# A change to a kernel

A Trainium2 kernel in Tile for eight cores. Each change is traced through the code before it is run; then its result is given, and at the end why.

## The inputs

From the reference program:

~~~python
kernel_name = 'mk_xattn_ffn_d1_seqx_r4_6c2756'
~~~

The reference program's inputs, by name, type and shape, before any split over the cores:

~~~text
x: bfloat16 [8, 256, 256]
ctx_1024: bfloat16 [8, 256, 256]
L0_xattn_wq: bfloat16 [256, 256]
L0_xattn_bq: bfloat16 [256]
L0_xattn_wk: bfloat16 [256, 256]
L0_xattn_bk: bfloat16 [256]
L0_xattn_wv: bfloat16 [256, 256]
L0_xattn_bv: bfloat16 [256]
L0_ffn_wqkv: bfloat16 [2, 256, 1536]
L0_ffn_q_scale: bfloat16 [2, 64]
L0_ffn_k_scale: bfloat16 [2, 64]
L0_ffn_wo: bfloat16 [2, 512, 256]
L0_ffn_ln_g: bfloat16 [2, 256]
L0_ffn_ln_b: bfloat16 [2, 256]
L0_ffn_w1: bfloat16 [2, 256, 1364]
L0_ffn_b1: bfloat16 [2, 1364]
L0_ffn_w2: bfloat16 [2, 682, 256]
L0_ffn_b2: bfloat16 [2, 256]
~~~

## The kernel

This version passes the check below.

~~~python
import numpy as np
import ml_dtypes
import concourse.bass as bass
import concourse.tile as tile
from concourse import mybir
BF = mybir.dt.bfloat16
F32 = mybir.dt.float32
ALU = mybir.AluOpType
ACTF = mybir.ActivationFunctionType
AX = mybir.AxisListType
NEG = -1e30
HID = 682
def input_shard_spec():
    core = ("core_a", "core_b", "hbm")
    return {"x": (core, None, None), "ctx_1024": (core, None, None)}
def _consts():
    bf = ml_dtypes.bfloat16
    p = np.arange(128)
    parts = {}
    parts["ident"] = np.eye(128)
    pm = np.zeros((128, 2))
    pm[:, 0] = (p // 16) % 2 == 0
    pm[:, 1] = (p // 16) % 2 == 1
    parts["pmask"] = pm
    sel32 = np.zeros((128, 16))
    for g in range(4):
        for h in range(16):
            sel32[32 * g + h, h] = -1.0
    sel64 = np.zeros((128, 8))
    for g in range(2):
        for h in range(8):
            sel64[64 * g + h, h] = -1.0
    parts["sel32"] = sel32
    parts["sel64"] = sel64
    parts["m_up"] = np.where(p[None, :] >= p[:, None], 0.0, NEG)
    parts["m_lo"] = np.where(p[None, :] <= p[:, None], 0.0, NEG)
    half = np.arange(0, 64, 2, dtype=np.float64)
    inv = 1.0 / 10000.0 ** (half / 64)
    t = np.arange(256, dtype=np.float64)
    fr = t[:, None] * inv[None, :]
    fr = np.concatenate([fr, fr], -1)
    base = (half + 0.4 * 64) / (1.4 * 64)
    power = (t - 128) / 64.0
    sc = base[None, :] ** power[:, None]
    sc = np.concatenate([sc, sc], -1)
    sgn = np.where(np.arange(64) < 32, 1.0, -1.0)[None, :]
    cos, sin = np.cos(fr), np.sin(fr) * sgn
    tabs = np.stack([cos * sc * 8.0, sin * sc * 8.0, cos / sc, sin / sc], 1)
    parts["tabs"] = tabs.reshape(2, 128, 256).transpose(1, 0, 2).reshape(128, 512)
    offs, o = {}, 0
    for k, v in parts.items():
        offs[k] = (o, o + v.shape[1])
        o += v.shape[1]
    packed = np.concatenate(list(parts.values()), axis=1).astype(bf)
    return packed, offs
SCHED = (
    "0000a00b00111100000000000011110101010101010101010101010101010101010101010101010101010101010101010101"
    "0101010101010101010101010101010101010101010101010101010101010101010101010101010101010101010101010101"
    "01010101010101010101010101010101010101f"
)
SCHED_END = (
    "11111111111111111111"
)
def kernel(tc, ins, outs):
    nc = tc.nc
    out = outs[0]
    packed, offs = _consts()
    d_packed = nc.inline_tensor(packed, name="c_packed")
    with (
        tc.tile_pool(name="const", bufs=1) as cp,
        tc.tile_pool(name="work", bufs=1) as wp,
        tc.tile_pool(name="stat", bufs=4) as sp,
        tc.tile_pool(name="big", bufs=1, space=bass.MemoryType.PSUM) as pb,
        tc.tile_pool(name="small", bufs=1, space=bass.MemoryType.PSUM) as ps,
    ):
        def big(t, shape, dt=F32):
            return pb.tile(shape, dt, tag=f"big{t}", name=f"big{t}")
        def small(t, slot, shape, dt=F32):
            return ps.tile(shape, dt, tag=f"s{slot}{t}", name=f"s{slot}{t}")
        def order(later, earlier):
            tc.add_manual_dep(later.ins, earlier.ins.name, mybir.DependencyInfo(mybir.DependencyClass.NoSync, mybir.DependencyReason.DATA), reason="order")
        state = {"last": None, "set": None}
        def act(o, i, f, any_set=False, **kw):
            if any_set:
                return nc.scalar.activation(o, i, f, **kw)
            want = "gelu_and_others" if f == ACTF.Gelu else "natural_log_exp_and_others"
            if state["set"] != want:
                ld = nc.scalar.preload_act_table_set(want)
                for prev in state["last"] or ():
                    order(ld, prev)
                state["set"], state["ld"], state["last"] = want, ld, []
            ins_ = nc.scalar.activation(o, i, f, **kw)
            order(ins_, state["ld"])
            state["last"].append(ins_)
            return ins_
        x_sb = cp.tile([128, 2, 256], BF, name="x_sb")
        ctx_sb = cp.tile([128, 2, 256], BF, name="ctx_sb")
        ncol = packed.shape[1]
        cpk = cp.tile([128, ncol], BF, name="cpk")
        K = {k: cpk[:, a:b] for k, (a, b) in offs.items()}
        ident = K["ident"]
        def one(r, n=128):
            return ident[:, r:r + 1].broadcast_to([128, n])
        wq = cp.tile([128, 2, 256], BF, name="wq")
        wk = cp.tile([128, 2, 256], BF, name="wk")
        wv = cp.tile([128, 2, 256], BF, name="wv")
        rows = cp.tile([128, 256], BF, name="rows")
        srow = cp.tile([128, 128], BF, name="srow")
        bk_r = cp.tile([128, 256], BF, name="bk_r")
        bq_r = cp.tile([128, 256], BF, name="bq_r")
        bv_r = cp.tile([128, 256], BF, name="bv_r")
        vrow = cp.tile([128, 128], BF, name="vrow")
        b1row = cp.tile([128, 2, 1536], BF, name="b1row")
        onec = cp.tile([128, 1], BF, name="onec")
        nc.vector.memset(onec[:], 1.0)
        junk = cp.tile([128, 512], BF, name="junk")
        nc.vector.memset(junk[:], 0.0)
        nc.vector.memset(bk_r[:], 0.0)
        nc.gpsimd.memset(bv_r[:], 0.0)
        nc.gpsimd.memset(bq_r[:], 0.0)
        lnb = cp.tile([128, 1], F32, name="lnb")
        nc.vector.memset(lnb[:], 16.0 * float(np.log(2.0)))
        mhalf = cp.tile([128, 16], F32, name="mhalf")
        nc.vector.memset(mhalf[:], -0.5)
        nc.vector.memset(rows[:], 0.0)
        nc.vector.memset(srow[:], 0.0)
        nc.vector.memset(vrow[:], 0.0)
        nc.vector.memset(b1row[:], 0.0)
        def wload(e, t, src):
            e.dma_start(out=t, in_=src.rearrange("(k p) n -> p k n", p=128))
        c0 = offs["pmask"][1]
        nc.sync.dma_start(out=x_sb[:], in_=ins["x"][0].rearrange("(t p) d -> p t d", p=128))
        nc.scalar.dma_start(out=ctx_sb[:], in_=ins["ctx_1024"][0].rearrange("(t p) d -> p t d", p=128))
        nc.sync.dma_start(out=cpk[:, 0:c0], in_=d_packed[:, 0:c0])
        wload(nc.scalar, wk[:], ins["L0_xattn_wk"][:, :])
        nc.sync.dma_start(out=bk_r[0:1, :], in_=ins["L0_xattn_bk"][:].unsqueeze(0))
        wload(nc.scalar, wv[:], ins["L0_xattn_wv"][:, :])
        nc.sync.dma_start(out=bv_r[0:1, :], in_=ins["L0_xattn_bv"][:].unsqueeze(0))
        wload(nc.sync, wq[:], ins["L0_xattn_wq"][:, :])
        nc.sync.dma_start(out=bq_r[0:1, :], in_=ins["L0_xattn_bq"][:].unsqueeze(0))
        W = []
        for l in range(2):
            w = {}
            w["qkv"] = cp.tile([128, 2, 1536], BF, name=f"wqkv{l}")
            w["wo"] = cp.tile([128, 4, 256], BF, name=f"wo{l}")
            w["w1"] = cp.tile([128, 2, 1536], BF, name=f"w1{l}")
            w["w2"] = cp.tile([128, 6, 256], BF, name=f"w2{l}")
            nc.gpsimd.memset(w["w1"][:, :, 1364:1536], 0.0)
            nc.gpsimd.memset(w["w2"][:, 5, :], 0.0)
            W.append(w)
        for l in range(2):
            w = W[l]
            if l == 0:
                nc.sync.dma_start(out=srow[0:1, :], in_=ins["L0_ffn_q_scale"][:, :].flatten().unsqueeze(0))
                nc.sync.dma_start(out=srow[1:2, :], in_=ins["L0_ffn_k_scale"][:, :].flatten().unsqueeze(0))
                nc.sync.dma_start(out=cpk[:, c0:ncol], in_=d_packed[:, c0:ncol])
                nc.sync.dma_start(out=vrow[0:4, :], in_=ins["L0_ffn_ln_g"][:, :].rearrange("l (c p) -> (l c) p", p=128))
                nc.sync.dma_start(out=vrow[4:8, :], in_=ins["L0_ffn_ln_b"][:, :].rearrange("l (c p) -> (l c) p", p=128))
                nc.sync.dma_start(out=b1row[0:1, :, 0:1364], in_=ins["L0_ffn_b1"][:, :].unsqueeze(0))
                nc.sync.dma_start(out=rows[0:2, :], in_=ins["L0_ffn_b2"][:, :])
            wload(nc.sync, w["qkv"][:], ins["L0_ffn_wqkv"][l])
            wload(nc.sync, w["wo"][:], ins["L0_ffn_wo"][l])
            wload(nc.sync, w["w1"][:, :, 0:1364], ins["L0_ffn_w1"][l])
            wload(nc.sync, w["w2"][:, 0:5, :], ins["L0_ffn_w2"][l][0:640])
            nc.sync.dma_start(out=w["w2"][0:42, 5, :], in_=ins["L0_ffn_w2"][l][640:682])
        def ln_stats(src):
            st = sp.tile([128, 6], F32, name="st")
            ag = sp.tile([128, 2], F32, name="ag")
            rs = sp.tile([128, 1], F32, name="rs")
            nc.vector.bn_stats(st[:], src)
            nc.vector.bn_aggr(ag[:], st[:])
            nc.vector.tensor_scalar(ag[:, 1:2], ag[:, 1:2], 1e-5, None, op0=ALU.add)
            nc.gpsimd.tensor_tensor(rs[:], ag[:, 1:2], mhalf[:, 0:1], op=ALU.pow)
            return ag[:, 0:1], rs[:]
        def ln_apply(dst, src, mu, rs):
            nc.vector.tensor_scalar(dst, src, mu, rs, op0=ALU.subtract, op1=ALU.mult)
        mm = nc.tensor.matmul
        def warm(dst, src, n):
            for _ in range(n):
                mm(dst, src[:, 0:128], src, start=True, stop=True)
        recs = cp.tile([128, 64], F32, name="recs")
        ctxT = wp.tile([128, 2, 256], BF, name="ctxT")
        xnT = wp.tile([128, 2, 256], BF, name="xnT")
        xn = wp.tile([128, 2, 256], BF, name="xn")
        pmf = wp.tile([128, 2], F32, name="pmf")
        kT = wp.tile([128, 2, 2, 256], BF, name="kT")
        qT = wp.tile([128, 2, 256], BF, name="qT")
        vA = wp.tile([128, 2, 16, 17], BF, name="vA")
        nc.gpsimd.memset(vA[:, :, :, 16:17], 1.0)
        vec = wp.tile([128, 8], F32, name="vec")
        def prep_vec():
            pvec = small(1, "A", [128, 128], BF)
            nc.tensor.transpose(pvec[:], vrow[:], ident)
            nc.vector.tensor_copy(vec[:], pvec[:, 0:8])
        E = mybir.EngineType
        x1 = wp.tile([128, 2, 256], F32, name="x1")
        XTs = [wp.tile([128, 2, 258], BF, name=f"XT{l}") for l in range(2)]
        ys = [wp.tile([128, 256], BF, name=f"y{t}") for t in range(2)]
        L = []
        for l in range(2):
            d = {}
            d["oT"] = wp.tile([128, 4, 258], BF, name=f"oT{l}")
            nc.gpsimd.memset(d["oT"][:, :, 0:1], 0.0)
            nc.gpsimd.memset(XTs[l][:, :, 0:1], 0.0)
            d["vB"] = wp.tile([128, 2, 8, 65], BF, name=f"vB{l}")
            nc.gpsimd.memset(d["vB"][:, :, :, 64:65], 1.0)
            d["tb"] = wp.tile([128, 2, 2, 2, 64], BF, name=f"tb{l}")
            d["hat"] = [None, None]
            L.append(d)
        ld = nc.scalar.preload_act_table_set("natural_log_exp_and_others")
        state["set"], state["ld"], state["last"] = "natural_log_exp_and_others", ld, []
        def prep_tab():
            pq_ = small(0, "A", [128, 2, 2, 64])
            for j in range(2):
                mm(pq_[:, j], one(j), srow[:], start=True, stop=True)
            tv = K["tabs"].rearrange("p (t j a d) -> p t j a d", t=2, j=2, a=2)
            for l in range(2):
                for j in range(2):
                    nc.vector.tensor_tensor(L[l]["tb"][:, :, j], tv[:, :, j], pq_[:, j, l, None, None, :].broadcast_to([128, 2, 2, 64]), op=ALU.mult)
        def chain(t, exact=False):
            a, b = 128 * t, 128 * t + 128
            def stat(shape, name, dt=F32):
                return sp.tile(shape, dt, name=f"{name}_{t}")
            def ln(src, dst):
                st, ag, rs = stat([128, 6], "st"), stat([128, 2], "ag"), stat([128, 1], "rs")
                nc.vector.bn_stats(st[:], src)
                yield
                nc.vector.bn_aggr(ag[:], st[:])
                yield
                nc.vector.tensor_scalar(ag[:, 1:2], ag[:, 1:2], 1e-5, None, op0=ALU.add)
                yield
                nc.gpsimd.tensor_tensor(rs[:], ag[:, 1:2], mhalf[:, 0:1], op=ALU.pow)
                yield
                ln_apply(dst, src, ag[:, 0:1], rs[:])
                yield
            if exact:
                mx = stat([128, 16], "mx")
                mxb = stat([128, 4, 32], "mxb", BF)
                nc.vector.memset(mxb[:], 0.0)
                for c in range(2):
                    for gp in range(2):
                        u = big(t, [128, 2, 2, 256])
                        for par in range(2):
                            for gi in range(2):
                                g = 2 * gp + gi
                                sl = slice(32 * g, 32 * g + 32)
                                mm(u[:, gi, par, :], qT[sl, c, a:b], kT[sl, par, c, :], start=True, stop=True)
                        b0 = 8 * c + 4 * gp
                        nc.vector.tensor_reduce(mx[:, b0:b0 + 4], u[:].rearrange("p a b k -> p (a b) k"), axis=AX.X, op=ALU.max)
                nc.vector.tensor_copy(mxb[:, :, 0:16], mx[:, None, :].broadcast_to([128, 4, 16]))
                pm = small(t, "A", [128, 128], BF)
                nc.tensor.transpose(pm[:], mxb[:].rearrange("p a b -> p (a b)"), ident)
                mT = wp.tile([128, 128], BF, name=f"mT{t}")
                nc.vector.tensor_copy(mT[:], pm[:])
            P = wp.tile([128, 2, 2, 2, 2, 2, 128], BF, name=f"P{t}")
            for gp in range(2):
                for kt in range(2):
                    u = big(kt, [128, 2, 2, 2, 128])
                    for c in range(2):
                        for par in range(2):
                            for gi in range(2):
                                g = 2 * gp + gi
                                sl = slice(32 * g, 32 * g + 32)
                                mm(u[:, gi, c, par, :], kT[sl, par, c, 128 * kt:128 * kt + 128], qT[sl, c, a:b], start=True, stop=not exact)
                                if exact:
                                    h = 8 * c + 2 * g + par
                                    mm(u[:, gi, c, par, :], K["sel32"][sl, h:h + 1].broadcast_to([32, 128]), mT[sl, :], start=False, stop=True)
                    yield
                    act(P[:, kt, gp], u[:], ACTF.Exp, scale=0.25)
                    yield
            po = small(t, "A", [128, 16, 32])
            for gg in range(2):
                for c in range(2):
                    for h in range(8 * c + 4 * gg, 8 * c + 4 * gg + 4):
                        g, par = (h % 8) // 2, h % 2
                        for kt in range(2):
                            mm(po[:, h, 0:17], P[:, kt, g // 2, g % 2, c, par, :], vA[:, kt, h, :], start=(kt == 0), stop=(kt == 1))
                yield
            rec = recs[:, 16 * t:16 * t + 16]
            nc.vector.reciprocal(rec, po[:, :, 16])
            yield
            tmp = stat([128, 16, 16], "tmp")
            nc.vector.tensor_tensor(tmp[:], po[:, :, 0:16], rec[:, :, None].broadcast_to([128, 16, 16]), op=ALU.mult)
            yield
            nc.vector.tensor_tensor(x1[:, t, :], tmp[:].rearrange("p h d -> p (h d)"), x_sb[:, t, :], op=ALU.add)
            yield
            Xb = stat([128, 256], "Xb", BF)
            yield from ln(x1[:, t, :], Xb[:])
            pt = small(t, "B", [128, 2, 128], BF)
            for c in range(2):
                nc.tensor.transpose(pt[:, c, :], Xb[:, 128 * c:128 * c + 128], ident)
            yield
            nc.vector.tensor_copy(XTs[0][:, :, 1 + a:1 + b], pt[:])
            yield
            for l in range(2):
                w, d, XT = W[l], L[l], XTs[l]
                oT, vB, tb = d["oT"], d["vB"], d["tb"]
                hs = (XT[:, 0, 1 + a:1 + b], XT[:, 1, a:b])
                u = [small(t, "B", [128, 512]), small(t, "A", [128, 512])]
                pvv = big(t, [128, 512])
                raw = wp.tile([128, 2, 8, 64], BF, name=f"raw{l}{t}")
                sq = wp.tile([128, 16, 64], BF, name=f"sq{l}{t}")
                fl = "p h d -> p (h d)"
                for dst, j in ((u[1], 1), (u[0], 0), (pvv, 2)):
                    for k in range(2):
                        mm(dst[:], hs[k], w["qkv"][:, k, 512 * j:512 * j + 512], start=(k == 0), stop=(k == 1))
                    yield
                    if j == 1:
                        nc.vector.tensor_copy(raw[:, 1].rearrange(fl), u[1][:])
                        yield
                    elif j == 0:
                        nc.scalar.square(sq[:, 0:8].rearrange(fl), u[0][:])
                        yield
                        nc.vector.tensor_tensor(sq[:, 8:16], raw[:, 1], raw[:, 1], op=ALU.mult)
                        yield
                        nc.scalar.copy(raw[:, 0].rearrange(fl), u[0][:])
                        yield
                nc.scalar.copy(vB[:, t, :, 0:64], pvv[:].rearrange("p (h d) -> p h d", d=64))
                yield
                uA = wp.tile([128, 2, 8, 64], BF, name=f"uA{l}{t}")
                uB = wp.tile([128, 2, 8, 64], BF, name=f"uB{l}{t}")
                n2 = stat([128, 16], "n2")
                rn = stat([128, 16, 2], "rn", BF)
                sf = stat([128, 16, 32], "sf", BF)
                def half(e, hf):
                    si, so = slice(32 * hf, 32 * hf + 32), slice(32 - 32 * hf, 64 - 32 * hf)
                    e.tensor_tensor(uB[:, :, :, so], raw[:, :, :, si], tb[:, t, :, 1, None, si].broadcast_to([128, 2, 8, 32]), op=ALU.mult)
                nc.vector.tensor_tensor(sf[:], sq[:, :, 0:32], sq[:, :, 32:64], op=ALU.add)
                yield
                half(nc.gpsimd, 0)
                yield
                nc.vector.tensor_reduce(n2[:], sf[:], axis=AX.X, op=ALU.add)
                yield
                nc.vector.tensor_scalar(n2[:], n2[:], 1e-24, None, op0=ALU.max)
                yield
                act(n2[:], n2[:], ACTF.Ln, scale=float(2.0 ** 32))
                yield
                half(nc.vector, 1)
                yield
                act(rn[:], n2[:, :, None].broadcast_to([128, 16, 2]), ACTF.Exp, scale=-0.5, bias=lnb[:])
                yield
                nc.vector.tensor_tensor(uA[:], raw[:], tb[:, t, :, 0, None, :].broadcast_to([128, 2, 8, 64]), op=ALU.mult)
                yield
                ud = None if exact else big(t, [128, 2, 4, 128])
                def mask(dsts, m):
                    for par in range(2):
                        mm(dsts[par], ident, K[m][:, None, :].broadcast_to([128, 4, 128]), start=True, stop=False)
                if not exact:
                    mask([ud[:, 0], ud[:, 1]], "m_up")
                    yield
                nc.vector.tensor_tensor(uA[:], uA[:], uB[:], op=ALU.add)
                yield
                ht = wp.tile([128, 16, 64], BF, name=f"ht{l}{t}")
                hf_ = ht[:].rearrange("p h d -> p (h d)")
                hat = wp.tile([128, 8, 128], BF, name=f"hat{l}{t}")
                nc.vector.tensor_tensor(ht[:].rearrange("p h (a b) -> p h a b", b=2), uA[:].rearrange("p j h (a b) -> p (j h) a b", b=2), rn[:, :, None, :].broadcast_to([128, 16, 32, 2]), op=ALU.mult)
                yield
                pts = []
                for j in (1, 0):
                    pt = small(t, "AB"[j], [128, 4, 128], BF)
                    pts.append(pt)
                    for c in range(4):
                        nc.tensor.transpose(pt[:, c, :], hf_[:, 512 * j + 128 * c:512 * j + 128 * c + 128], ident)
                    yield
                nc.scalar.copy(hat[:, 4:8], pts[0][:])
                yield
                nc.vector.tensor_copy(hat[:, 0:4], pts[1][:])
                yield
                d["hat"][t] = hat
                if exact:
                    mxs = []
                    for bl in range(t + 1):
                        u = big(t, [128, 2, 4, 128])
                        for par in range(2):
                            mm(u[:, par], ident, K["m_lo" if bl == t else "m_up"][:, None, :].broadcast_to([128, 4, 128]), start=True, stop=False)
                        for c in range(4):
                            for par in range(2):
                                sl = slice(64 * par, 64 * par + 64)
                                mm(u[:, par, c, :], hat[sl, c, :], d["hat"][bl][sl, 4 + c, :], start=False, stop=(c == 3))
                        mx = stat([128, 4, 2], "lmx")
                        nc.vector.tensor_reduce(mx[:].rearrange("p c par -> p par c"), u[:], axis=AX.X, op=ALU.max)
                        mxs.append(mx)
                    if t:
                        nc.vector.tensor_max(mxs[0][:], mxs[0][:], mxs[1][:])
                    mxb = stat([128, 2, 64], "lmxb", BF)
                    nc.vector.memset(mxb[:], 0.0)
                    nc.vector.tensor_copy(mxb[:, :, 0:8], mxs[0][:].rearrange("p c par -> p (c par)")[:, None, :].broadcast_to([128, 2, 8]))
                    pm = small(t, "A", [128, 128], BF)
                    nc.tensor.transpose(pm[:], mxb[:].rearrange("p a b -> p (a b)"), ident)
                    mT = wp.tile([128, 128], BF, name=f"mT{t}")
                    nc.vector.tensor_copy(mT[:], pm[:])
                    ud = big(t, [128, 2, 4, 128])
                    mask([ud[:, 0], ud[:, 1]], "m_up")
                P = wp.tile([128, t + 1, 2, 4, 128], BF, name=f"lP{l}{t}")
                def scores(dsts, bl):
                    kh = d["hat"][bl]
                    for c in range(4):
                        for par in range(2):
                            sl = slice(64 * par, 64 * par + 64)
                            mm(dsts[par][:, c, :], kh[sl, 4 + c, :], hat[sl, c, :], start=False, stop=(c == 3 and not exact))
                            if exact:
                                h = 2 * c + par
                                mm(dsts[par][:, c, :], K["sel64"][sl, h:h + 1].broadcast_to([64, 128]), mT[sl, :], start=False, stop=(c == 3))
                scores([ud[:, 0], ud[:, 1]], t)
                yield
                act(P[:, t], ud[:], ACTF.Exp)
                yield
                if t:
                    us = [small(t, z, [128, 4, 128]) for z in "AB"]
                    mask([us[0][:], us[1][:]], "m_lo")
                    yield
                    scores([us[0][:], us[1][:]], 0)
                    yield
                    for par in range(2):
                        act(P[:, 0, par], us[par][:], ACTF.Exp)
                        yield
                po = big(t, [128, 2, 4, 128])
                bls = (1, 0) if t else (0,)
                for par in range(2):
                    for c in range(4):
                        for bl in bls:
                            mm(po[:, par, c, 0:65], P[:, bl, par, c, :], vB[:, bl, 2 * c + par, :], start=(bl == bls[0]), stop=(bl == 0))
                    yield
                ro = 32 + 16 * l + 8 * t
                rec = recs[:, ro:ro + 8]
                nc.vector.reciprocal(rec, po[:, :, :, 64])
                yield
                o = wp.tile([128, 4, 2, 64], BF, name=f"o{l}{t}")
                nc.vector.tensor_tensor(o[:].rearrange("p c par d -> p par c d"), po[:, :, :, 0:64], rec.rearrange("p (a c) -> p a c", a=2)[:, :, :, None].broadcast_to([128, 2, 4, 64]), op=ALU.mult)
                yield
                pt = small(t, "A", [128, 4, 128], BF)
                for c in range(4):
                    nc.tensor.transpose(pt[:, c, :], o[:, c].rearrange("p a d -> p (a d)"), ident)
                yield
                nc.vector.tensor_copy(oT[:, :, 1 + a:1 + b], pt[:])
                yield
                ph = small(t, "B", [128, 256])
                for hv in range(2):
                    cs = slice(128 * hv, 128 * hv + 128)
                    s0 = 1 if hv == 0 else 0
                    mm(ph[:, cs], XT[:, hv, s0 + a:s0 + b], ident, start=True, stop=False)
                    for k in range(4):
                        mm(ph[:, cs], oT[:, k, s0 + a:s0 + b], w["wo"][:, k, cs], start=False, stop=(k == 3))
                yield
                hn = stat([128, 256], "hn", BF)
                lng = ln(ph[:], hn[:])
                next(lng)
                yield
                pr = small(t, "A", [128, 256])
                if l == 0:
                    px = pr[:].rearrange("p (c q) -> p c q", c=2)
                    for c in range(2):
                        cs = slice(128 * c, 128 * c + 128)
                        mm(px[:, c, :], ident, XT[:, c, 1 + a:1 + b], start=(c == 0), stop=False)
                        mm(px[:, c, :], rows[:, cs], one(0), start=False, stop=False)
                        for k in range(4):
                            mm(px[:, c, :], w["wo"][:, k, cs], oT[:, k, 1 + a:1 + b], start=False, stop=False)
                else:
                    mm(pr[:], one(1), rows[:], start=True, stop=False)
                    for c in range(2):
                        mm(pr[:, 128 * c:128 * c + 128], XT[:, c, 1 + a:1 + b], ident, start=False, stop=False)
                    for k in range(4):
                        mm(pr[:], oT[:, k, 1 + a:1 + b], w["wo"][:, k, :], start=False, stop=False)
                yield
                yield from lng
                hT = wp.tile([128, 2, 128], BF, name=f"hT{l}{t}")
                pts = [small(t, "B", [128, 128], BF), big(t, [128, 128], BF)]
                for c in range(2):
                    nc.tensor.transpose(pts[c][:], hn[:, 128 * c:128 * c + 128], ident)
                yield
                for c in range(2):
                    g_, b_ = vec[:, 2 * l + c:2 * l + c + 1], vec[:, 4 + 2 * l + c:5 + 2 * l + c]
                    if c:
                        act(hT[:, c, :], pts[c][:], ACTF.Identity, scale=g_, bias=b_, any_set=True)
                    else:
                        nc.vector.tensor_scalar(hT[:, c, :], pts[c][:], g_, b_, op0=ALU.mult, op1=ALU.add)
                    yield
                at = wp.tile([128, 6, 128], BF, name=f"at{l}{t}")
                gl = wp.tile([128, 6, 128], BF, name=f"gl{l}{t}")
                ub = big(t, [128, 2, 4, 128])
                uc = small(t, "B", [128, 2, 2, 128])
                for tile_, c0, n in ((ub, 0, 4), (uc, 4, 2)):
                    for j in (1, 0):
                        for i in range(n):
                            col = HID * j + 128 * (c0 + i)
                            for k in range(2):
                                mm(tile_[:, j, i, :], w["w1"][:, k, col:col + 128], hT[:, k, :], start=(k == 0), stop=False)
                            mm(tile_[:, j, i, :], b1row[:, l, col:col + 128], one(0), start=False, stop=True)
                        yield
                        if j == 1:
                            act(gl[:, c0:c0 + n, :], tile_[:, 1, 0:n, :], ACTF.Gelu)
                            yield
                    nc.vector.tensor_tensor(at[:, c0:c0 + n, :], tile_[:, 0, 0:n, :], gl[:, c0:c0 + n, :], op=ALU.mult)
                    yield
                for ks in ((0, 1, 2, 3), (4, 5)):
                    for k in ks:
                        if l == 0:
                            for c in range(2):
                                mm(px[:, c, :], w["w2"][:, k, 128 * c:128 * c + 128], at[:, k, :], start=False, stop=(k == 5 and c == 1))
                        else:
                            mm(pr[:], at[:, k, :], w["w2"][:, k, :], start=False, stop=(k == 5))
                    yield
                if l == 0:
                    nc.scalar.copy(XTs[1][:, :, 1 + a:1 + b], px)
                else:
                    nc.vector.tensor_tensor(ys[t][:], pr[:], x1[:, t, :], op=ALU.add)
                yield
        ch = [chain(0), chain(1)]
        def vproj(pv, t):
            for k in range(2):
                mm(pv[:, t, :], ctxT[:, k, 128 * t:128 * t + 128], wv[:, k, :], start=(k == 0), stop=False)
            mm(pv[:, t, :], one(0), bv_r[:], start=False, stop=True)
        evs = [cp.tile([128, 8, 256], BF, name=f"every{t}") for t in range(2)]
        engs = [nc.sync, nc.scalar]
        ok = cp.tile([128, 64], F32, name="ok")
        okm = cp.tile([128, 1], BF, name="okm")
        okg = cp.tile([1, 1], F32, name="okg")
        fl_my = cp.tile([1, 2], BF, name="fl_my")
        fl_all = cp.tile([1, 8, 2], BF, name="fl_all")
        bad = cp.tile([1, 1], mybir.dt.int32, name="bad")
        def gather(t):
            cuts = (0, 128) if t == 0 else (0, 64, 128)
            parts = [slice(a, b) for a, b in zip(cuts, cuts[1:])]
            with tc.collective(replica_groups=[list(range(8))], shared_outs=[evs[t][p] for p in parts], sems=len(parts)) as cc:
                for p, sem in zip(parts, cc.sems):
                    cc.remote_dma_broadcast_einops(evs[t][p], ys[t][p], remote_sem=sem, repeat="R p f -> S p R f")
                for p, sem in zip(parts, cc.sems):
                    cc.wait_inc(sem, 16, acquire=[evs[t][p]])
            for i, p in enumerate(parts):
                n_ = 2 if t == 0 else 1
                for h in range(n_):
                    rk = slice(8 // n_ * h, 8 // n_ * (h + 1))
                    rows_ = slice(128 * t + p.start, 128 * t + p.stop)
                    engs[(h + i) % 2].dma_start(out=out[rk, rows_, :].rearrange("r p d -> p r d"), in_=evs[t][p, rk, :])
        def advance(i):
            try:
                next(ch[i])
                return True
            except StopIteration:
                return False
        def flags():
            nc.vector.tensor_scalar(ok[:], recs[:], 2.0 ** -90, None, op0=ALU.is_ge)
            nc.vector.scalar_tensor_tensor(ok[:], recs[:], 2.0 ** 60, ok[:], op0=ALU.is_le, op1=ALU.mult)
            nc.vector.tensor_reduce(okm[:], ok[:], axis=AX.X, op=ALU.min)
            pc = small(0, "A", [1, 1])
            mm(pc[:], okm[:], onec[:], start=True, stop=True)
            nc.vector.tensor_scalar(fl_my[:], pc[:].broadcast_to([1, 2]), 127.5, None, op0=ALU.is_ge)
        def flag_send():
            with tc.collective(replica_groups=[list(range(8))], shared_outs=[fl_all[:]], sems=1) as cc:
                cc.remote_dma_broadcast_einops(fl_all[:], fl_my[:], remote_sem=cc.sems[0], repeat="R p f -> S p R f")
                cc.wait_inc(cc.sems[0], 16, acquire=[fl_all[:]])
        pvt = []
        def token(c):
            if c in "01":
                next(ch[int(c)], None)
            elif c == "a":
                pvt.append(small(1, "B", [128, 2, 256]))
                vproj(pvt[0], 0)
            elif c == "b":
                vproj(pvt[0], 1)
                nc.vector.tensor_copy(vA[:, :, :, 0:16], pvt[0][:].rearrange("p t (h d) -> p t h d", d=16))
            elif c == "f":
                flags()
        with tc.manual_schedule(engines={E.PE, E.DVE, E.Activation, E.Pool}):
            st2 = [ln_stats(x_sb[:, t, :]) for t in range(2)]
            warm(big(0, [128, 512])[:], junk[:], 7)
            pt = small(0, "A", [128, 2, 256], BF)
            for t in range(2):
                for c in range(2):
                    nc.tensor.transpose(pt[:, c, 128 * t:128 * t + 128], ctx_sb[:, t, 128 * c:128 * c + 128], ident)
            nc.scalar.copy(ctxT[:], pt[:])
            nc.vector.tensor_copy(pmf[:], K["pmask"])
            for t in range(2):
                ln_apply(xn[:, t, :], x_sb[:, t, :], *st2[t])
            pk = small(1, "A", [128, 2, 256])
            for c in range(2):
                for k in range(2):
                    mm(pk[:, c, :], wk[:, k, 128 * c:128 * c + 128], ctxT[:, k, :], start=(k == 0), stop=False)
                mm(pk[:, c, :], bk_r[:, 128 * c:128 * c + 128], one(0, 256), start=False, stop=True)
            act(kT[:, 0], pk[:], ACTF.Copy, scale=pmf[:, 0:1], any_set=True)
            pt = small(0, "A", [128, 2, 256], BF)
            for t in range(2):
                for c in range(2):
                    nc.tensor.transpose(pt[:, c, 128 * t:128 * t + 128], xn[:, t, 128 * c:128 * c + 128], ident)
            nc.vector.tensor_copy(xnT[:], pt[:])
            nc.vector.tensor_scalar(kT[:, 1], pk[:], pmf[:, 1:2], None, op0=ALU.mult)
            pq = big(0, [128, 2, 256])
            for c in range(2):
                for k in range(2):
                    mm(pq[:, c, :], wq[:, k, 128 * c:128 * c + 128], xnT[:, k, :], start=(k == 0), stop=False)
                mm(pq[:, c, :], bq_r[:, 128 * c:128 * c + 128], one(0, 256), start=False, stop=True)
            nc.scalar.copy(qT[:], pq[:])
            prep_vec()
            prep_tab()
            for c in SCHED:
                token(c)
        gather(0)
        flag_send()
        for c in SCHED_END:
            token(c)
        gather(1)
        nc.vector.tensor_reduce(okg[:], fl_all[:, :, 0], axis=AX.X, op=ALU.min)
        nc.vector.tensor_scalar(bad[:], okg[:], 0.5, None, op0=ALU.is_lt)
        flag = nc.values_load(bad[:], min_val=0, max_val=1)
        with tc.If(flag > 0, preferred_fallthrough_block=False):
            state["set"], state["last"] = None, None
            ex = [chain(0, True), chain(1, True)]
            more = True
            while more:
                r = [next(g, "end") for g in ex]
                more = "end" not in r
            for t in range(2):
                gather(t)
~~~

## The check

Each version is built for the chip and then run in the instruction-level simulator with its race detector on. The run must end, and the outputs must be finite and agree with the reference within bounds. A version can fail by a data race, a semaphore race, a deadlock, NaN or inf, wrong values, a read of memory that it has not written, or a refusal by the build. The simulator fills memory that was never written with NaN and refuses most reads of bytes that still belong to an earlier tile. Tile gives a tile its slot at its first write; tiles of one tag take their slots in the order in which the code first writes them, while other ready work may be reordered; a deadlock over slots is found when the kernel is built.

## Change 1, to the kernel above

~~~diff
--- before.py
+++ after.py
@@ -54,12 +54,12 @@
     packed = np.concatenate(list(parts.values()), axis=1).astype(bf)
     return packed, offs
 SCHED = (
-    "0000a00b00111100000000000011110101010101010101010101010101010101010101010101010101010101010101010101"
-    "0101010101010101010101010101010101010101010101010101010101010101010101010101010101010101010101010101"
-    "01010101010101010101010101010101010101f"
+    "0000a000b0101101010001100101100110111110010001000001000010011010010101011101010111110100001101110011"
+    "1110010000011010010110000100101011110011010000101000101110011111000100110010111000111101111101010100"
+    "11101101111000101001010100110010001111010111100"
 )
 SCHED_END = (
-    "11111111111111111111"
+    "11111111111f"
 )
 def kernel(tc, ins, outs):
     nc = tc.nc
~~~

### Trace

1. The diff has one hunk with two strings. `SCHED` grows from 239 to 247 characters: `a` and `b` stay near the front, the `0`/`1` order is irregular, and `f` is gone. `SCHED_END` becomes eleven `1`s and then `f`. This touches the program order of both chains on PE, DVE, ACT and Pool, the PSUM tags `big0`, `big1`, `sA0`, `sB0`, `sA1`, `sB1`, the shared tiles `XTs`, `oT`, `vB`, `hat`, and the tiles that `flags()` uses: `recs`, `ok`, `okm`, `onec`, `pc`, `fl_my`.

2. Do both chains still finish? The yields before the layer loop number 20 (8 attention, 2 `po`, 3 to `x1`, 5 in `ln`, 2 for `XTs[0]`). A layer has 52 yields for t=0 and 56 for t=1, where the `if t:` block adds four. The totals are 124 and 132. The new `SCHED` holds 124 zeros and 121 ones, and the tail adds 11 ones, making 132. Chain 0 therefore writes `ys[0]` before `gather(0)`, and chain 1 writes `ys[1]` before `gather(1)`. The counts close.

3. Can the chains collide on `big0`/`big1` in early attention, where `u = big(kt, ...)` ignores t? The prefix `0000a000b0` brings chain 0 to step 8, its last Exp, before chain 1 starts. Chain 1 reaches step 8 when chain 0 is at 16. Chain 0 next uses `big0` at step 27 (`pvv`). No lifetimes overlap, so this closes.

4. Are `a` and `b` still in time? `b` writes `vA` after chain 0 step 7, and the first read of `vA` is step 9. `pvt` in `sB1` is read out by `b` before chain 1 first uses that tag at step 19. This closes.

5. Does chain 1 ever read chain 0's data too early? Counting by hand (chain 0 needed / actual):
 - `XT[:, 1, a:b]`, column 128, layer 0, chain 1 step 21: needs 20, has 34.
 - `d["hat"][0]`, layer 0, step 47: needs 44, has 53.
 - `vB[:, 0]`, layer 0, step 50: needs 28, has at least 59.
 - `oT` column 128, step 56: needs 51, has 68.
 - `XTs[1]` column 128, step 77: needs 72, has 89.
 - layer 1 `hat`, step 103: needs 96, has 105.
 - layer 1 `oT`, step 112: needs 103, has 117.
 The last group `00` ends chain 0 at 124 with chain 1 at 121. Every read follows its write; the remaining PSUM tags are private to one t, and their order within a chain is unaltered.

6. Do the irregular turns mix ACT tables? `act` inserts `preload_act_table_set(want)` whenever the set changes, orders it after the previous activations and orders the activation after it. Extra switches cost time only: the Trainium skill's ScalarE page puts one at about 2.7 µs. The eleven tail steps begin at chain 1 step 122, the first Gelu matmuls of layer 1, and the same orders apply outside the manual block.

7. Is `f` still before its consumer? The lines are `gather(0)`, `flag_send()`, `for c in SCHED_END: token(c)`, `gather(1)`. `flag_send` contains `cc.remote_dma_broadcast_einops(fl_all[:], fl_my[:], ...)`, which reads `fl_my`. The only write to that tile in the file is in `flags()`: `nc.vector.tensor_scalar(fl_my[:], pc[:].broadcast_to([1, 2]), 127.5, None, op0=ALU.is_ge)`. No memset covers it. Formerly `f` ended `SCHED`, so this write came before the send. Now `flags()` is called after eleven further chain steps, and those come after `flag_send()`.

8. Could dependency tracking put the write first anyway? Dependencies follow the code's access order: the broadcast is traced with no earlier writer, so the later `tensor_scalar` becomes a write after a read. It must wait for the send, not the reverse. The send therefore takes two BF16 values per core from a tile that nobody has written, and that has no slot from an earlier write either. `fl_all` would receive those bytes from all eight ranks, and `nc.vector.tensor_reduce(okg[:], fl_all[:, :, 0], ...)` would consume them.

9. Are the other parts of the late `flags()` sound? `recs` has all 64 columns written by then (chain 1's last, at step 108), and `pc` takes `sA0` after chain 0 has ended. The only damage is the order against the send.

10. Ranking: the chain reordering is clean by count, while the read of `fl_my` before its sole write is certain on every schedule. The unfilled bytes should be caught at the broadcast itself, before a NaN flag could steer `bad`. How the builder treats a read of a tile with no slot is not printed; a refusal or a stall over the slot is the smaller alternative. The forecast is a failure by a read of never-written memory.

Verdict before the run: it reads memory that it has not written, or goes out of bounds (chance of passing: 3 in 100).

### Result

The version read memory that it had not written, or went out of bounds.

~~~text
concourse.bass_interp.WorkerFailure: Worker process crashed during simulation: 1 (exit code 1), 2 (exit code 1), 3 (exit code 1), 4 (exit code 1), 5 (exit code 1), 6 (exit code 1), 7 (exit code 1), 8 (exit code 1)
Worker 1 raised RuntimeError: Attempt to read data for sbuf tensor fl_my_208 (id: 56) accessed memory that's uninitialized
(The other workers' errors are in this exception's `raised`, and on stderr.)
~~~

## Trying a fix

Steps 7 and 8 already found this fault: the tensor `fl_my_208` in Worker 1's message is the `fl_my` that `flag_send()` broadcasts before `flags()` fills it. Moving `flag_send()` below the `SCHED_END` loop supplies the order and keeps the late `f`.

~~~diff
--- before.py
+++ after.py
@@ -596,7 +596,7 @@
                 token(c)
         gather(0)
-        flag_send()
         for c in SCHED_END:
             token(c)
+        flag_send()
         gather(1)
         nc.vector.tensor_reduce(okg[:], fl_all[:, :, 0], axis=AX.X, op=ALU.min)
~~~

The sole write of `fl_my` is now traced before the broadcast, so the send waits for it, and `okg` still reads `fl_all` later. The collectives keep their order: `gather(0)`, flags, `gather(1)`. All 64 columns of `recs` are written before `f`, and `sA0` is free by then. The remaining risk is a slip in the irregular interleaving of the chains that the crash hid; the step counts speak against it. Chance of passing: 93 in 100.

The patched version passed the check.

The pass confirms that the new order supplies `fl_my` before the send; the patched version was not run on a chip. The patch cures the fault and keeps both schedule strings. Ending `SCHED` with `f`, before `gather(0)`, would also mend it, at the cost of that part of the change; no run tested this.

## Why change 1 failed

The check's own rule decides the case: memory that has not been written may as a rule not be read. Dependencies follow the order of accesses in the code, so a write placed after a read cannot supply it. Before the change, `f` at the end of `SCHED` protected `flag_send()`.

A chip would be harmed too (not run): each core would broadcast leftover bytes, `okg` and `bad` would be computed from them, and the exact path behind `tc.If(flag > 0, ...)` would run or be skipped regardless of `recs`. For in-range inputs the outputs might still be right, but the guard would mean nothing.

The trace in hindsight. Steps 7 and 8 decide the case, and both hold. The recount agrees: 124 zeros and 121 ones in `SCHED`, eleven ones after it, 20 yields before the layers, 52 and 56 per layer, and chain 0 at exactly 60 where step 5 says "at least 59".

The first result settles step 10's doubt about a refusal or a stall over a slot: the build went through and the simulator stopped at the read. It left steps 3 to 6 untested to the end. The patched version keeps the same two strings and passes, which supports those steps, the eleven tail steps outside the manual block included, and step 9's view that the late `flags()` is otherwise sound.

To carry over. When tokens of a hand-written schedule move across a send, list each tile the send reads and check that the token which writes it still comes earlier in the code; balanced step counts do not show this.
